# A change to a kernel

A Trainium2 kernel in raw Bass. Each change is traced through the code before it is run; then its result is given, and at the end why.

## The inputs

The reference program's inputs, by name, type and shape:

~~~text
x: float32 [4, 1024, 512]
cond_2048: float32 [4, 1024]
cond_1024: float32 [4, 512]
L0_cond_norm1_g: float32 [512]
L0_cond_norm1_b: float32 [512]
L0_cond_norm2_g: float32 [512]
L0_cond_norm2_b: float32 [512]
L0_cond_Wx: float32 [1024, 512]
L0_cond_bx: float32 [1024]
L0_cond_Wz: float32 [1024, 512]
L0_cond_bz: float32 [1024]
L0_cond_Wf: float32 [512, 1024]
L0_cond_bf: float32 [512]
L0_cond_Wada: float32 [1536, 1024]
L0_cond_bada: float32 [1536]
L0_cond_Wc1: float32 [1024, 1024]
L0_cond_bc1: float32 [1024]
L0_cond_Wc2: float32 [1024, 1024]
L0_cond_bc2: float32 [1024]
L0_cond_Wdbc1: float32 [96, 1024]
L0_cond_Wdt1: float32 [1024, 64]
L0_cond_bdt1: float32 [1024]
L0_cond_Alog1: float32 [1024, 16]
L0_cond_Dp1: float32 [1024]
L0_cond_Wdbc2: float32 [96, 1024]
L0_cond_Wdt2: float32 [1024, 64]
L0_cond_bdt2: float32 [1024]
L0_cond_Alog2: float32 [1024, 16]
L0_cond_Dp2: float32 [1024]
~~~

## The kernel

This version passes the check below. Parts that the changes do not touch are left out, as marked.

~~~python
import math
import concourse.bass as bass
from concourse import mybir
from contextlib import ExitStack
fp32 = mybir.dt.float32
ALU = mybir.AluOpType
ACT = mybir.ActivationFunctionType
B, S, D, E, N, R = 4, 1024, 512, 1024, 16, 64
P = 128
TC = 512
NC = B * S // TC
DT = D // P
ET = E // P
KE = E // P
TB = TC // P
RD = R + 2 * N
LOW = -40.0
EPS = 1e-5
PA, PBZ, PZD, PDP, PBX, NP_ = 0, N, N + 1, N + 2, N + 3, N + 4
NU = 2 * B * ET
def setup_kernel(nc, t, scratch):
    with ExitStack() as ctx:
        def sb(name, shape):
            return ctx.enter_context(nc.sbuf_tensor(name, shape, fp32))
        def sem(name):
            return ctx.enter_context(nc.semaphore(name))
        ident, par = t["ident"], t["par_sb"]
# ... lines 28 to 53 left out
        ps = [ctx.enter_context(nc.psum_tensor(f"ps{i}", [P, TC], fp32)) for i in range(8)]
# ... lines 55 to 79 left out
        def xn_tile(c, d):
            return xn2[:, TB * c:TB * (c + 1), d * P:(d + 1) * P]
        NF = 2 * ET
        FA = 2
        FX = 8
        FN = FX - 1
# ... lines 86 to 88 left out
            def load_small():
                for n, src, m in ((0, "g1", 0), (1, "b1", 0), (2, "bada", 0), (3, "bada", 1), (6, "bada", 2)):
                    sp.dma_start(rows[:, n, :], t[src][m * D:(m + 1) * D].partition_broadcast(B)).then_inc(rows_in, 16)
                sp.dma_start(bz[:], t["bz"]).then_inc(fold_in, 16)
                sp.dma_start(wdbc[:], t["wdbcT"]).then_inc(fold_in, 16)
                sp.dma_start(par[:], t["par"]).then_inc(fold_in, 16)
                for n, name in enumerate(("g2", "b2")):
                    sp.dma_start(cols[:, n, :], t[name]).then_inc(cols_in, 16)
                sp.dma_start(bfb[:], t["bf"].partition_broadcast(P)).then_inc(cols_in, 16)
            def gain_round_trip():
                sp.wait_ge(row_step, 5)
                sp.dma_start(scratch["gs"], rows[:, 4:6, :]).then_inc(gs_out, 16)
                sp.dma_start(scratch["gate"], rows[:, 6, :]).then_inc(gs_out, 16)
                sp.wait_ge(gs_out, 32)
                sp.dma_start(gs[:].rearrange("p b m d -> p (b m d)"),
                             scratch["gs"].rearrange("b m d -> (b m d)").partition_broadcast(P)).then_inc(gs_in, 16)
            def store_tokens(c):
                sp.wait_ge(xnt_ready, DT * (c + 1))
                for d in range(DT):
                    sp.dma_start(scratch["xn"][c, :, d, :].rearrange("p (j t) -> p j t", j=TB),
                                 xn_tile(c, d)).then_inc(xnt_first[c] if c < 2 else xnt_out, 16)
            def store_folded(g):
                sp.wait_ge(wczt_ready, g + 1)
                sp.dma_start(scratch["wz"][g], wczt[:, g % 2, :]).then_inc(wcz_out[g % 2], 16)
            def store_projection(d, c):
                sp.wait_ge(dbo_ready[d], c + 1)
                sp.dma_start(scratch["dl"][d, c], dbo[0:R, d, :]).then_inc(dbo_out[d], 16)
                sp.dma_start(scratch["bc"][d, c // 2, :, c % 2 * TC:(c % 2 + 1) * TC],
                             dbo[R:RD, d, :]).then_inc(dbo_out[d], 16)
            def load_first_units():
                for k in range(2):
                    sp.wait_ge(wcz_out[k], 16)
                    sp.dma_start(wz0[:, k, :], scratch["wz"][k]).then_inc(unit_in[k], 16)
                    sp.dma_start(wdt[:, k, :], t["wdtT"][k]).then_inc(unit_in[k], 16)
            def load_first_products():
                sp.wait_ge(dbo_out[0], 64)
                sp.wait_ge(ones_ready, 1)
                for h in range(2):
                    sp.dma_start(dl[0:R, h * TC:(h + 1) * TC], scratch["dl"][0, h]).then_inc(dl_in, 16)
                sp.dma_start(dl[R:R + N, :], scratch["bc"][0, 0, 0:N, :]).then_inc(dl_in, 16)
                for i in range(BR):
                    sp.dma_start(bst[:, i, :], scratch["bc"][0, 0, POOLED[i], :].partition_broadcast(P)).then_inc(b_in[i], 16)
# ... lines 131 to 171 left out
        def _(pool):
            nc.gpsimd.memset(ident[:], 0.0).then_inc(id_ready, 1)
            pool.wait_ge(id_ready, 1)
            nc.gpsimd.affine_select(out=ident[:], in_=ident[:], compare_op=ALU.not_equal, fill=1.0, base=0,
# ... lines 176 to 206 left out
        def _(act):
            act.dma_start(wz[:], t["Wz"]).then_inc(wz_in, 16)
            nc.scalar.preload_act_table_set("natural_log_exp_and_others")
            act.wait_ge(cc_step, 1)
            nc.scalar.activation(cc[:], cc[:], ACT.Exp, scale=-1.0).then_inc(cc_step, 1)
            act.wait_ge(cc_step, 2)
            nc.scalar.activation(cc[:], cc[:], ACT.Ln, bias=1.0).then_inc(cc_step, 1)
            act.wait_ge(cc_step, 3)
            nc.scalar.activation(cc[:], cc[:], ACT.Exp, scale=-1.0).then_inc(cc_step, 1)
            act.wait_ge(fold_in, 48)
            nc.scalar.activation(par[:, :, :, PA:PA + N].rearrange("p a e n -> p (a e) n"),
# ... lines 218 to 220 left out
            def transposed_tokens(c):
                for d in range(DT):
                    act.wait_ge(xnt_mm, DT * c + d + 1)
                    nc.scalar.activation(xn_tile(c, d), ps[7][:].rearrange("p (j t) -> p j t", j=TB), ACT.Identity,
                                         scale=cols[:, 0, d:d + 1], bias=cols[:, 1, d:d + 1]).then_inc(xnt_ready, 1)
            def normalised(c):
                act.wait_ge(off_ready, c + 1)
                if c == 0:
                    act.wait_ge(ada_mm, 3)
                for j in range(TB):
                    nc.scalar.activation(xn2[:, TB * c + j, :], xin[:, c % 2, j, :], ACT.Identity, scale=rs[:, 1, j:j + 1],
                                         bias=off[:, j:j + 1]).then_inc(n2_ready, 1)
            for f in range(NF + 1):
# ... lines 234 to 237 left out
                if f < NF:
                    act.wait_ge(fold_mm, f + 1)
                    if f >= 2:
                        act.wait_ge(wczt_mm, f - 1)
                    nc.scalar.activation(wcz[:, f % 2, :], ps[f % 2][:], ACT.Copy).then_inc(wcz_ready, 1)
                    act.wait_ge(bias_mm, f + 1)
                    bcz = par[:, f // ET, f % ET, PBZ:PBZ + 1]
                    nc.scalar.activation(bcz, ps[4][:, f:f + 1], ACT.Identity, bias=bcz).then_inc(bcz_ready, 1)
                if f >= 1:
                    act.wait_ge(wczt_mm, f)
                    if f >= 3:
                        act.wait_ge(wcz_out[(f - 1) % 2], 16 * ((f - 1) // 2))
                    nc.scalar.activation(wczt[:, (f - 1) % 2, :], ps[2 + (f - 1) % 2][:], ACT.Copy).then_inc(wczt_ready, 1)
                if f == ET:
                    nc.scalar.activation(wproj[:, 0].rearrange("p a r -> p (a r)"), ps[5][:, 0:DT * RD],
                                         ACT.Copy).then_inc(proj_ready[0], 1)
                    nc.scalar.activation(dbias[:, 0:1], ps[5][0:RD, DT * RD:DT * RD + 1],
                                         ACT.Copy).then_inc(proj_ready[0], 1)
                    act.wait_ge(proj_ready[0], 2)
                if FX <= f < FX + 2:
# ... lines 258 to 335 left out
        def _(pe):
# ... lines 337 to 366 left out
            def transpose_tokens(c, d):
                pe.wait_ge(n2_ready, TB * (c + 1))
                if c + d > 0:
                    pe.wait_ge(xnt_ready, DT * c + d)
                for j in range(TB):
                    last = nc.tensor.matmul(ps[7][:, j * P:(j + 1) * P], xn2[:, TB * c + j, d * P:(d + 1) * P],
                                            ident[:], start=True, stop=True, is_transpose=True)
                last.then_inc(xnt_mm, 1)
            def project(d, c, bank):
                for k in range(DT):
                    last = nc.tensor.matmul(bank[0:RD, :], wproj[:, d, k, :], xn_tile(c, k),
                                            start=(k == 0), stop=(k == DT - 1))
                last.then_inc(dbc_mm[d], 1)
            pe.wait_ge(wz_in, 16)
            pe.wait_ge(id_ready, 2)
            for f in range(NF + 1):
# ... lines 383 to 388 left out
                for k in range(KE):
                    if f < NF:
                        last = nc.tensor.matmul(ps[f % 2][:], wct[:, f % 2, k, :], wz[:, k, :],
                                                start=(k == 0), stop=(k == KE - 1))
                        if k == KE - 1:
# ... lines 394 to 402 left out
                if f < NF:
                    for k in range(KE):
                        last = nc.tensor.matmul(ps[4][:, f:f + 1], wct[:, f % 2, k, :], bz[:, k:k + 1],
                                                start=(k == 0), stop=(k == KE - 1), skip_group_check=True)
                    last.then_inc(bias_mm, 1)
                if FX <= f < FX + 2:
                    c = f - FX
                    pe.wait_ge(proj_ready[0], 2)
                    pe.wait_ge(xnt_ready, DT * (c + 1))
                    if c >= 1:
                        pe.wait_ge(dbo_ready[0], c)
                    project(0, c, ps[5])
            pe.wait_ge(wcz_ready, NF)
            pe.wait_ge(proj_ready[1], 2)
            for c in range(2):
                project(1, c, ps[c % 2])
KINDS = "EVEVAVAPAVAPAPAV"
SCALE_STEPS = {0: (4, 0), 2: (4, 1), 3: (6, 0), 5: (6, 1), 6: (8, 0), 7: (8, 1),
               8: (10, 0), 9: (10, 1), 10: (12, 0), 11: (12, 1), 12: (14, 0), 13: (14, 1)}
SPREAD = [n for n in range(N) if KINDS[n] == "E"]
SEQ = ET * N
HR = 4
DR = 2
BR = 4
KD = R + N + 1
def kind(q):
    return KINDS[q % N]
def before(kinds, q):
    return sum(KINDS.count(x) * (q // N) + KINDS[:q % N].count(x) for x in kinds)
POOLED = [q for q in range(NU * N) if kind(q) in "VP"]
TURNED = [q for q in range(NU * N) if kind(q) in "AE"]
SCALED = [q for q in range(NU * N) if kind(q) == "A"]
def inflow_step(i):
    return max(POOLED[i - DR] + 1, POOLED[i] // N * N - 2)
INFLOWS_AT = {q: [i for i in range(DR, len(POOLED)) if inflow_step(i) == q] for q in range(NU * N)}
def ssm_kernel(nc, t, scratch):
    with ExitStack() as ctx:
        def sb(name, shape):
            return ctx.enter_context(nc.sbuf_tensor(name, shape, fp32))
        def sem(name):
            return ctx.enter_context(nc.semaphore(name))
        ident, par = t["ident"], t["par_sb"]
        cres = sb("cres", [P, N, S])
        bst, dl, xn, wz, wdt = (t[n] for n in ("bst", "dl", "xn0", "wzs", "wdt"))
        hbuf = sb("hbuf", [P, HR, S])
        delta, du = (sb(n, [P, 2, S]) for n in ("delta", "du"))
        soft, ud, yrd, silu, ybuf, dec, dut = (sb(n, [P, S]) for n in (
            "soft", "ud", "yrd", "silu", "ybuf", "dec", "dut"))
        abuf = sb("abuf", [P, 2, S])
        bt = sb("bt", [P, 2, ET, N])
        diag = sb("diag", [P, len(SPREAD), ET, P])
        wf = sb("wf", [P, ET, D])
        wx = sb("wx", [P, D])
        skip, xres, gateb = (sb(n, [P, D]) for n in ("skip", "xres", "gateb"))
        y = ctx.enter_context(nc.psum_tensor("y", [P, S], fp32))
        slot = [ctx.enter_context(nc.psum_tensor(f"slot{i}", [P, S], fp32)) for i in range(2)]
        mbw = ctx.enter_context(nc.psum_tensor("mb", [P, S], fp32))
        mb = [mbw[:, 0:TC], mbw[:, TC:S]]
        b_in, unit_in, xn_in, dl_in, ones_ready = (t[n] for n in ("b_in", "unit_in", "xn_in", "dl_in", "ones_ready"))
        c_in = [sem(f"c_in{n}") for n in range(N)]
        last_in = sem("last_in")
        rest_in, early_in, tile6_in, rest_step, rest_ready, tail_step, tail_ready = (sem(n) for n in (
            "rest_in", "early_in", "tile6_in", "rest_step", "rest_ready", "tail_step", "tail_ready"))
        wx_in, wf_in, yf_in, yp_in, gate_in, si_in = (sem(n) for n in (
            "wx_in", "wf_in", "yf_in", "yp_in", "gate_in", "si_in"))
        y_out, yg_out, out_out, si_out = (sem(n) for n in ("y_out", "yg_out", "out_out", "si_out"))
        turned, bt_mm, dut_mm, scaled, bt_ready, dut_ready = (sem(n) for n in (
            "turned", "bt_mm", "dut_mm", "scaled", "bt_ready", "dut_ready"))
        dps_mm, z_mm, mx_mm, ytr_mm, ud_mm, summed, proj_mm = (sem(n) for n in (
            "dps_mm", "z_mm", "mx_mm", "ytr_mm", "ud_mm", "summed", "proj_mm"))
        soft_step, soft_ready, ud_ready, decay_ready, y_read, sig_step, sig_ready = (sem(n) for n in (
            "soft_step", "soft_ready", "ud_ready", "decay_ready", "y_read", "sig_step", "sig_ready"))
        delta_ready, du_ready, scanned, dve_prod, silu_ready, gated, proj_read = (sem(n) for n in (
            "delta_ready", "du_ready", "scanned", "dve_prod", "silu_ready", "gated", "proj_read"))
        pool_b, pool_prod, res_step, out_ready = (sem(n) for n in ("pool_b", "pool_prod", "res_step", "out_ready"))
        diag_ready = [sem(f"diag_ready{i}") for i in range(len(SPREAD))]
        xc_in, pj_in, dbc_mm, dbc_ready, dbc_out = (sem(n) for n in (
            "xc_in", "pj_in", "dbc_mm", "dbc_ready", "dbc_out"))
        block = ctx.enter_context(nc.Block())
        xc = wf[:, 0:DT, :]
        wproj = wf[:, DT:DT + 2, :].rearrange("p a d -> p (a d)")[:, 0:2 * DT * RD].rearrange(
            "p (a k r) -> p a k r", a=2, k=DT)
        dbias = wf[0:RD, DT:DT + 2, :].rearrange("p a d -> p (a d)")[:, 2 * DT * RD:2 * DT * RD + 2]
        dbc = wf[0:RD, DT + 2:DT + 4, :]
        TAIL = (B - 1) * ET
        def backward(k):
            return k // ET % 2 == 1
        def wtile(k):
            return k % (2 * ET)
        def pair(k):
            return k // (2 * ET) * ET + k % ET
        def half(h):
            return slice(h * TC, (h + 1) * TC)
        def gates(k):
            return k > 0 and backward(k - 1)
        def has_mx(k):
            return not gates(k) and k % (2 * ET) != 0
        def mx_index(k):
            return k // (2 * ET) * ET + (ET - 1 if backward(k) else k % ET - 1)
        def z_step(k):
            return 9 if gates(k) else 7
        def projection_of(k):
            return (k // (2 * ET) - 1) * ET + k % ET if gates(k) and k >= 2 * ET else None
        def dbc_job(k):
            return k - ET - 1 if ET < k < ET + 1 + NC - 2 else None
        def z_bank(k, h):
            return mb[h] if k > 0 else y[:, half(h)]
        def wait_scanned_out(eng, q):
            if kind(q) == "V":
                eng.wait_ge(dve_prod, before("V", q + 1))
            else:
                eng.wait_ge(scanned, q + 1)
        def wait_product(eng, q):
            if kind(q) == "V":
                eng.wait_ge(dve_prod, before("V", q + 1))
            else:
                eng.wait_ge(pool_prod, before("PAE", q + 1))
        def yp_tile(i):
            return (ybuf if i < TAIL - 1 else soft)[:].rearrange("p (e t) -> p e t", e=ET)
        def gated_tile(e):
            if e < DT:
                return xn[:, e // 2, e % 2 * 2:e % 2 * 2 + 2, :].rearrange("p a t -> p (a t)")
            return (delta[:, 0, :], du[:, 0, :], ud[:], ybuf[:])[e - DT]
        def skip_tile(i):
            if i == TAIL - 1:
                return wz[:, 0, :]
            return skip[:] if i < TAIL else cres[:, i - TAIL, 0:D]
        def x_tile(i):
            if i == TAIL - 1:
                return wx[:]
            return xres[:] if i < TAIL else cres[:, i - TAIL, D:2 * D]
        def tail_bank(i):
            j = i - TAIL
            if j in (2, 3):
                return slot[1][:, half(j - 2)]
            if j in (4, 5):
                return y[:, half(j - 4)]
            return mb[j % 2]
        def wait_loaded(eng, i):
            if i == TAIL - 1:
                eng.wait_ge(last_in, 48)
            else:
                eng.wait_ge(yp_in, 48 * (i + 1))
        @block.sync
        def _(sp):
            def load_weights(k):
                sp.dma_start(wz[:, k % 2, :], scratch["wz"][wtile(k)]).then_inc(unit_in[k % 2], 16)
                sp.dma_start(wdt[:, k % 2, :], t["wdtT"][wtile(k)]).then_inc(unit_in[k % 2], 16)
            def load_dl(g):
                if g >= 2:
                    sp.wait_ge(dbc_out, 128 * (g // 2))
                for h in range(2):
                    sp.dma_start(dl[0:R, half(h)], scratch["dl"][g % 2, g // 2 * 2 + h]).then_inc(dl_in, 16)
                sp.dma_start(dl[R:R + N, :], scratch["bc"][g % 2, g // 2, 0:N, :]).then_inc(dl_in, 16)
            def load_tokens(b, h):
                sp.dma_start(xn[:, h], scratch["xn"][2 * b + h]).then_inc(xn_in[h], 16)
            def load_b(i):
                q = POOLED[i]
                g = q // SEQ
                sp.dma_start(bst[:, i % BR, :],
                             scratch["bc"][g % 2, g // 2, q % N, :].partition_broadcast(P)).then_inc(b_in[i % BR], 16)
            def load_c(g, n):
                sp.dma_start(cres[:, n, :],
                             scratch["bc"][g % 2, g // 2, N + n, :].partition_broadcast(P)).then_inc(c_in[n], 16)
            def load_gate(b):
                sp.dma_start(gateb[:], scratch["gate"][b].partition_broadcast(P)).then_inc(gate_in, 16)
            def load_forward_y(k):
                if k < NU - 1 and projection_of(k) is not None:
                    sp.wait_ge(proj_mm, projection_of(k) + 1)
                elif 2 * ET <= k < NU - 1:
                    sp.wait_ge(proj_mm, projection_of(k - ET) + 1)
                if pair(k) > 0:
                    sp.wait_ge(yg_out, 16 * pair(k))
                sp.wait_ge(y_out, 16 * (pair(k) + 1))
                sp.dma_start(ybuf[:], scratch["yf"][pair(k)]).then_inc(yf_in, 16)
            def load_outcome(i, landed):
                sp.dma_start(skip_tile(i), scratch["xs"][i // TB, :, i % TB, :]).then_inc(landed, 16)
                sp.dma_start(x_tile(i), t["x"][i // TB, :, i % TB, :]).then_inc(landed, 16)
            def load_gated(i, landed):
                sp.dma_start(yp_tile(i), scratch["yg"][i // ET].rearrange("e p t -> p e t")[
                    :, :, i % ET * P:(i % ET + 1) * P]).then_inc(landed, 16)
            def store_gated(k):
                sp.wait_ge(gated, pair(k) + 1)
                sp.dma_start(scratch["yg"][k // (2 * ET), k % ET], ybuf[:]).then_inc(yg_out, 16)
            def store_result(i):
                sp.wait_ge(out_ready, i + 1)
                sp.dma_start(t["out"][i // TB, :, i % TB, :], skip_tile(i)).then_inc(out_out, 16)
            def load_last_gated(e):
                k = NU - ET + e
                sp.wait_ge(yg_out, 16 * (pair(k) + 1))
                sp.dma_start(gated_tile(e), scratch["yg"][B - 1, e]).then_inc(early_in if e < ET - 2 else tile6_in, 16)
            def store_dbc(j):
                c = j + 2
                for d in range(2):
                    sp.wait_ge(dbc_ready, 2 * j + d + 1)
                    sp.dma_start(scratch["dl"][d, c], dbc[0:R, d, :]).then_inc(dbc_out, 16)
                    sp.dma_start(scratch["bc"][d, c // 2, :, c % 2 * TC:(c % 2 + 1) * TC],
                                 dbc[R:RD, d, :]).then_inc(dbc_out, 16)
            for n in range(3):
                load_c(0, n)
            for k in range(NU):
# ... lines 604 to 606 left out
                for c in range(N):
# ... lines 608 to 635 left out
                    if k == NU - 1 and c == 0:
# ... lines 637 to 640 left out
                        sp.wait_ge(decay_ready, N * k)
                        sp.wait_ge(pool_b, before("VP", N * k))
                        sp.wait_ge(dut_mm, 2 * k)
                        for tile in range(ET - 2):
# ... lines 645 to 699 left out
        def _(pe):
            def delta_product(k):
                pe.wait_ge(unit_in[k % 2], 32 * (k // 2 + 1))
                pe.wait_ge(dl_in, 48 * (k // ET + 1))
                for h in range(2):
                    if k >= 2 and has_mx(k - 2):
                        pe.wait_ge(silu_ready, 2 * mx_index(k - 2) + h + 1)
                    elif k >= 2 and dbc_job(k - 2) is not None:
                        pe.wait_ge(dbc_ready, 2 * dbc_job(k - 2) + h + 1)
                    elif k >= 2 and h == 0 and projection_of(k - 2) is not None:
                        pe.wait_ge(proj_read, projection_of(k - 2) + 1)
                    elif k >= 1:
                        pe.wait_ge(dut_ready, 2 * k - 1 + h)
                    nc.tensor.matmul(mb[h], wdt[:, k % 2, :], dl[:, half(h)], start=True, stop=True).then_inc(dps_mm, 1)
            def z_part(k, h, ks):
                if 0 in ks:
                    pe.wait_ge(xn_in[h], 16 * (k // (2 * ET) + 1))
                    if k > 0 and gates(k - 1):
                        pe.wait_ge(gated, pair(k - 2) + 1)
                    elif k > 0:
                        pe.wait_ge(delta_ready, k + 1)
                for i in ks:
                    last = nc.tensor.matmul(z_bank(k, h), wz[:, k % 2, i * P:(i + 1) * P], xn[:, h, i, :],
                                            start=(i == 0), stop=(i == DT - 1))
                if DT - 1 in ks:
                    last.then_inc(z_mm, 1)
            def mx_part(k, h, ks):
                if 0 in ks:
                    pe.wait_ge(wx_in, 16 * (mx_index(k) + 1))
                    pe.wait_ge(dut_ready, 2 * (k + 1) + h + 1)
                for i in ks:
                    last = nc.tensor.matmul(mb[h], wx[:, i * P:(i + 1) * P], xn[:, h, i, :],
                                            start=(i == 0), stop=(i == DT - 1))
                if DT - 1 in ks:
                    last.then_inc(mx_mm, 1)
            def skip_terms(k):
                pe.wait_ge(ud_ready, 2 * k + 2)
                if k > 0:
                    pe.wait_ge(y_read, k)
                else:
                    pe.wait_ge(du_ready, 2)
                for j in range(ET):
                    last = nc.tensor.matmul(y[:, j * P:(j + 1) * P], ud[:, j * P:(j + 1) * P], ident[:],
                                            start=(j % TB == 0), stop=False, is_transpose=True, skip_group_check=True)
                last.then_inc(ud_mm, 1)
            def sum_chunk(q):
                wait_product(pe, q)
                for j in range(ET):
                    last = nc.tensor.matmul(y[:, j * P:(j + 1) * P], hbuf[:, q % HR, j * P:(j + 1) * P], ident[:],
                                            start=False, stop=(q % N == N - 1), is_transpose=True,
                                            skip_group_check=True)
                last.then_inc(summed, 1)
            def turn_inflow(q):
                a = before("A", q)
                pe.wait_ge(scaled, 2 * (a + 1))
                wait_scanned_out(pe, q - 2)
                for j in range(ET):
                    last = nc.tensor.matmul(slot[q % 2][:, j * P:(j + 1) * P], abuf[:, a % 2, j * P:(j + 1) * P],
                                            ident[:], start=True, stop=True, is_transpose=True)
                last.then_inc(turned, 1)
            def spread_inflow(q):
                pe.wait_ge(dut_ready, 2 * (q // N) + 2)
                i = SPREAD.index(q % N)
                pe.wait_ge(diag_ready[i], q // SEQ + 1)
                if q >= 2:
                    wait_scanned_out(pe, q - 2)
                for j in range(ET):
                    last = nc.tensor.matmul(slot[q % 2][:, j * P:(j + 1) * P], dut[:, j * P:(j + 1) * P], diag[:, i, j, :],
                                            start=True, stop=True)
                last.then_inc(turned, 1)
            def turn_b(g):
                bank = mb[0] if g > 0 else slot[1]
                if g > 0:
                    pe.wait_ge(du_ready, 2 * ET * g + 1)
                pe.wait_ge(dl_in, 48 * (g + 1))
                for j in range(ET):
                    last = nc.tensor.matmul(bank[:, j * N:(j + 1) * N], dl[R:R + N, j * P:(j + 1) * P],
                                            ident[R:R + N, R:R + N], start=True, stop=True, is_transpose=True)
                last.then_inc(bt_mm, 1)
            def turn_du(k, h):
                pe.wait_ge(du_ready, 2 * k + h + 1)
                if h == 0 and k % ET == 0 and k > 0:
                    pe.wait_ge(bt_ready, k // ET + 1)
                for j in range(TB):
                    last = nc.tensor.matmul(mb[h][:, j * P:(j + 1) * P],
                                            du[:, k % 2, (TB * h + j) * P:(TB * h + j + 1) * P], ident[:],
                                            start=True, stop=True, is_transpose=True)
                last.then_inc(dut_mm, 1)
            def transpose_y(k):
                pe.wait_ge(y_read, k + 1)
                pe.wait_ge(yf_in, 16 * (pair(k) + 1))
                for h in range(2):
# ... lines 792 to 797 left out
                    else:
                        pe.wait_ge(scanned, NU * N - 1)
                    bank = mb[h] if k < NU - 1 else slot[0][:, half(h)]
                    for j in range(TB):
                        nc.tensor.matmul(bank[:, j * P:(j + 1) * P], yrd[:, (TB * h + j) * P:(TB * h + j + 1) * P],
                                         ident[:], start=(j == 0), stop=False, is_transpose=True, skip_group_check=True)
                    for j in range(TB):
# ... lines 805 to 808 left out
            def make_dbc(j, d):
                if d == 0:
                    pe.wait_ge(xc_in, 16 * (j + 1))
                    pe.wait_ge(pj_in, 32)
                for i in range(DT):
                    last = nc.tensor.matmul(mb[d][0:RD, :], wproj[:, d, i, :], xc[:, i, :],
                                            start=(i == 0), stop=(i == DT - 1))
                last.then_inc(dbc_mm, 1)
            def project(i, bank, es):
                if 0 in es:
                    wait_loaded(pe, i)
                    pe.wait_ge(wf_in, 16)
                for e in es:
                    last = nc.tensor.matmul(bank, yp_tile(i)[:, e, :], wf[:, e, :], start=(e == 0), stop=(e == ET - 1))
                if ET - 1 in es:
                    last.then_inc(proj_mm, 1)
            def project_last(i, es):
                j = i - TAIL
                if 0 in es:
                    pe.wait_ge(early_in, 16 * (ET - 2))
                    if j < 2:
                        pe.wait_ge(gated, pair(NU - 2) + 1)
                    elif j < 4:
                        pe.wait_ge(dve_prod, before("V", NU * N))
                        pe.wait_ge(scanned, NU * N)
                    elif j < 6:
                        pe.wait_ge(y_read, NU)
                    else:
                        pe.wait_ge(proj_read, i - 5)
                if ET - 2 in es:
                    pe.wait_ge(tile6_in, 16)
                if ET - 1 in es:
                    pe.wait_ge(gated, B * ET)
                for e in es:
                    last = nc.tensor.matmul(tail_bank(i), gated_tile(e)[:, j * P:(j + 1) * P], wf[:, e, :],
                                            start=(e == 0), stop=(e == ET - 1))
                if ET - 1 in es:
                    last.then_inc(proj_mm, 1)
# ... lines 847 to 853 left out
            for k in range(NU):
                e, zs = k % ET, z_step(k)
                new_b = (k + 1) % ET == 0
                for c in range(N):
                    q = N * k + c
                    if kind(q) == "A":
                        turn_inflow(q)
                    elif kind(q) == "E":
                        spread_inflow(q)
                    if c == 3:
                        if k + 1 < NU:
                            delta_product(k + 1)
                        skip_terms(k)
                    if q >= 3:
                        sum_chunk(q - 3)
                    if c == 0 and k > 0 and has_mx(k - 1):
                        mx_part(k - 1, 1, range(2, DT))
                    if c == 0 and k > 0 and dbc_job(k - 1) is not None:
                        pe.wait_ge(dut_ready, 2 * k + 2)
                        make_dbc(dbc_job(k - 1), 1)
                    if c == 0 and k > 0 and projection_of(k - 1) is not None:
                        project(projection_of(k - 1), mb[0], range(ET // 2, ET))
                    if c == 7 and gates(k):
                        transpose_y(k - 1)
# ... lines 878 to 895 left out
                        pe.wait_ge(dut_ready, 2 * NU)
                    if k == NU - 1 and 1 <= c <= 4:
                        project(projection_of(k), mb[1], range(2 * (c - 1), 2 * c))
                    if k == NU - 1 and 9 <= c <= 14:
                        for i in range(TAIL, TAIL + 2):
                            project_last(i, (c - 9,))
                    if k == NU - 1 and c == 15:
                        for i in range(TAIL, TAIL + 2):
                            project_last(i, (ET - 2,))
            for q in range(NU * N - 3, NU * N):
                sum_chunk(q)
            project_last(TAIL + 2, range(ET - 1))
            transpose_y(NU - 1)
            project_last(TAIL + 3, range(ET - 1))
            for i in range(TAIL, TAIL + 4):
                project_last(i, (ET - 1,))
            for i in range(TAIL + 4, B * ET):
                project_last(i, range(ET))
        @block.scalar
        def _(act):
            nc.scalar.preload_act_table_set("natural_log_exp_and_others")
            def softplus_start(k):
                if k > 0:
                    act.wait_ge(delta_ready, k)
                if k >= 2 and has_mx(k - 2):
                    act.wait_ge(silu_ready, 2 * mx_index(k - 2) + 2)
                act.wait_ge(dps_mm, 2 * k + 2)
                nc.scalar.activation(soft[:], mbw[:], ACT.Abs).then_inc(soft_step, 1)
                act.wait_ge(soft_step, 2 * k + 1)
                nc.scalar.activation(soft[:], soft[:], ACT.Exp, scale=-1.0).then_inc(soft_step, 1)
            def softplus_end(k):
                act.wait_ge(soft_step, 2 * k + 2)
                nc.scalar.activation(soft[:], soft[:], ACT.Ln, bias=1.0).then_inc(soft_ready, 1)
            def skip_half(k, h):
                f = wtile(k)
                act.wait_ge(z_mm, 2 * k + h + 1)
                if k > 0:
                    act.wait_ge(ud_mm, k)
                nc.scalar.activation(ud[:, half(h)], z_bank(k, h), ACT.Identity, scale=par[:, f // ET, f % ET, PDP:PDP + 1],
                                     bias=par[:, f // ET, f % ET, PZD:PZD + 1]).then_inc(ud_ready, 1)
            def sigmoid_half(k, h):
                i = 2 * mx_index(k) + h
                act.wait_ge(mx_mm, i + 1)
                nc.scalar.activation(soft[:, half(h)], mb[h], ACT.Relu,
                                     bias=par[:, 0, k % ET, PBX:PBX + 1]).then_inc(sig_step, 1)
                act.wait_ge(sig_step, 3 * i + 1)
                nc.scalar.activation(soft[:, half(h)], soft[:, half(h)], ACT.Exp, scale=-1.0).then_inc(sig_step, 1)
                act.wait_ge(sig_step, 3 * i + 2)
                nc.scalar.activation(soft[:, half(h)], soft[:, half(h)], ACT.Ln, scale=math.exp(-LOW),
                                     bias=1.0).then_inc(sig_step, 1)
                act.wait_ge(sig_step, 3 * i + 3)
                nc.scalar.activation(soft[:, half(h)], soft[:, half(h)], ACT.Exp, scale=-1.0).then_inc(sig_ready, 1)
            def copy_y(k):
                act.wait_ge(summed, N * (k + 1))
                if k > 0 and backward(k - 1):
                    act.wait_ge(ytr_mm, 2 * pair(k - 1) + 2)
                elif k > 0:
                    act.wait_ge(y_out, 16 * (pair(k - 1) + 1))
                nc.scalar.activation(yrd[:], y[:], ACT.Copy).then_inc(y_read, 1)
            def scale_half(q, h):
                a, g, n = before("A", q), q // SEQ, q % N
                act.wait_ge(dut_ready, 2 * (q // N) + h + 1)
                act.wait_ge(bt_ready, g + 1)
                if a >= 2:
                    act.wait_ge(turned, before("AE", SCALED[a - 2] + 1))
                for j in range(TB * h, TB * h + TB):
                    last = nc.scalar.activation(abuf[:, a % 2, j * P:(j + 1) * P], dut[:, j * P:(j + 1) * P],
                                                ACT.Copy, scale=bt[:, g % 2, j, n:n + 1])
                last.then_inc(scaled, 1)
            def copy_bt(g):
                act.wait_ge(bt_mm, g + 1)
                bank = mb[0] if g > 0 else slot[1]
                nc.scalar.activation(bt[:, g % 2].rearrange("p e n -> p (e n)"), bank[:, 0:ET * N],
                                     ACT.Copy).then_inc(bt_ready, 1)
            def make_diagonal(g, i):
                n = SPREAD[i]
                act.wait_ge(bt_ready, g + 1)
                if g > 0:
                    act.wait_ge(turned, before("AE", (g * ET - 1) * N + n + 1))
                for j in range(ET):
                    last = nc.scalar.activation(diag[:, i, j, :], ident[:], ACT.Copy, scale=bt[:, g % 2, j, n:n + 1])
                last.then_inc(diag_ready[i], 1)
            def copy_dut(k, h):
                act.wait_ge(dut_mm, 2 * k + h + 1)
                if k > 0:
                    act.wait_ge(turned, before("AE", (k - 1) * N + SPREAD[-1] + 1))
                if k > 0:
                    act.wait_ge(scaled, len(SCALE_STEPS) * k - 1 + h)
                nc.scalar.activation(dut[:, half(h)], mb[h], ACT.Copy).then_inc(dut_ready, 1)
            def evict_dbc(j, d):
                act.wait_ge(dbc_mm, 2 * j + d + 1)
                if j > 0:
                    act.wait_ge(dbc_out, 64 * j)
                nc.scalar.activation(dbc[:, d, :], mb[d][0:RD, :], ACT.Identity,
                                     bias=dbias[:, d:d + 1]).then_inc(dbc_ready, 1)
            softplus_start(0)
            softplus_end(0)
            copy_bt(0)
            for h in range(2):
                skip_half(0, h)
            for h in range(2):
                copy_dut(0, h)
            for i in range(len(SPREAD)):
                make_diagonal(0, i)
            for k in range(NU):
                f, zs = wtile(k), z_step(k)
                new_b = (k + 1) % ET == 0
                for c in range(N):
                    q = N * k + c
                    if c == 0:
                        act.wait_ge(delta_ready, k + 1)
                    if kind(q) in "AE":
                        if before("AE", q) > 0:
                            act.wait_ge(scanned, TURNED[before("AE", q) - 1] + 1)
                        decays = dec[:]
                    else:
                        if q >= 2:
                            wait_scanned_out(act, q - 2)
                        elif q == 1:
                            act.wait_ge(bt_ready, 1)
                        decays = slot[q % 2][:]
                    nc.scalar.activation(decays, delta[:, k % 2, :], ACT.Exp,
                                         scale=par[:, f // ET, f % ET, PA + c:PA + c + 1]).then_inc(decay_ready, 1)
                    if c == 0 and k > 0 and k % ET == 0:
                        make_diagonal(k // ET, 1)
                    if c in SCALE_STEPS:
                        scale_half(N * k + SCALE_STEPS[c][0], SCALE_STEPS[c][1])
                    if c == 1 and k > 0 and has_mx(k - 1):
                        sigmoid_half(k - 1, 1)
                    if c in (0, 1) and k > 0 and dbc_job(k - 1) is not None:
                        evict_dbc(dbc_job(k - 1), c)
                    if c == 2 and k > 0:
                        copy_y(k - 1)
                    if k + 1 < NU:
                        if c == 4:
                            softplus_start(k + 1)
                        if c == 5:
                            softplus_end(k + 1)
                        if c in (zs + 2, zs + 4):
                            skip_half(k + 1, (c - zs - 2) // 2)
                        if c == zs + 4 and new_b:
                            copy_bt((k + 1) // ET)
                        if c == 14 and new_b:
                            make_diagonal((k + 1) // ET, 0)
                        if c == zs + 5:
                            copy_dut(k + 1, 0)
                        if c == min(zs + 7, N - 1):
                            copy_dut(k + 1, 1)
                    if c == 15 and has_mx(k):
                        sigmoid_half(k, 0)
            copy_y(NU - 1)
        @block.gpsimd
        def _(pool):
            def inflow(i):
                q = POOLED[i]
                k = q // N
                pool.wait_ge(b_in[i % BR], 16 * (i // BR + 1))
                pool.wait_ge(du_ready, 2 * k + 2)
                nc.gpsimd.tensor_tensor(bst[:, i % BR, :], bst[:, i % BR, :], du[:, k % 2, :], ALU.mult).then_inc(pool_b, 1)
            def product(q):
                pool.wait_ge(c_in[q % N], 16 * (q // SEQ + 1))
                pool.wait_ge(scanned, q + 1)
                nc.gpsimd.tensor_tensor(hbuf[:, q % HR, :], hbuf[:, q % HR, :], cres[:, q % N, :],
                                        ALU.mult).then_inc(pool_prod, 1)
            def finish_result(i):
                pool.wait_ge(proj_read, i + 1)
                pool.wait_ge(gate_in, 16 * (i // ET + 1))
                nc.gpsimd.tensor_tensor(skip_tile(i), skip_tile(i), gateb[:], ALU.mult).then_inc(res_step, 1)
                pool.wait_ge(res_step, i + 1)
                wait_loaded(pool, i)
                nc.gpsimd.tensor_tensor(skip_tile(i), skip_tile(i), x_tile(i), ALU.add).then_inc(out_ready, 1)
            for i in range(DR):
                inflow(i)
            for k in range(NU):
# ... lines 1070 to 1088 left out
        def _(dve):
            def finish_delta(k):
                dve.wait_ge(soft_ready, k + 1)
                if k >= 2:
                    dve.wait_ge(decay_ready, N * (k - 1))
                nc.vector.scalar_tensor_tensor(out=delta[:, k % 2, :], in0=mbw[:], scalar=0.0, in1=soft[:],
                                               op0=ALU.max, op1=ALU.add).then_inc(delta_ready, 1)
            def inflow_half(k, h):
                f = wtile(k)
                dve.wait_ge(ud_ready, 2 * k + h + 1)
                dve.wait_ge(delta_ready, k + 1)
                if k >= 2:
                    dve.wait_ge(pool_b, before("VP", N * (k - 1)))
                    dve.wait_ge(dut_mm, 2 * (k - 1))
                nc.vector.scalar_tensor_tensor(out=du[:, k % 2, half(h)], in0=z_bank(k, h),
                                               scalar=par[:, f // ET, f % ET, PBZ:PBZ + 1],
                                               in1=delta[:, k % 2, half(h)], op0=ALU.add, op1=ALU.mult).then_inc(du_ready, 1)
            def silu_half(k, h):
                dve.wait_ge(sig_ready, 2 * mx_index(k) + h + 1)
                if h == 0:
                    stored = k // (2 * ET) * (ET - 1) + (ET - 1 if backward(k) else k % ET - 1)
                    if stored > 0:
                        dve.wait_ge(si_out, 16 * stored)
                nc.vector.scalar_tensor_tensor(out=silu[:, half(h)], in0=mb[h],
                                               scalar=par[:, 1, k % ET, PBX:PBX + 1],
                                               in1=soft[:, half(h)], op0=ALU.add, op1=ALU.mult).then_inc(silu_ready, 1)
            def gate_y(k):
                b, e = k // (2 * ET), k % ET
                if e > 0:
                    dve.wait_ge(si_in, 16 * ((ET - 1) * b + e))
                else:
                    dve.wait_ge(silu_ready, 2 * mx_index(k) + 2)
                bank = mbw if k < NU - 1 else slot[0]
                dve.wait_ge(ytr_mm, 2 * pair(k) + 2)
                nc.vector.tensor_tensor(ybuf[:], bank[:], silu[:], ALU.mult).then_inc(gated, 1)
            def read_projection(i, bank):
                dve.wait_ge(proj_mm, i + 1)
                wait_loaded(dve, i)
                nc.vector.tensor_tensor(skip_tile(i), bank, skip_tile(i), ALU.add).then_inc(proj_read, 1)
# ... lines 1128 to 1130 left out
            for k in range(NU):
                zs = z_step(k)
                step = -1 if backward(k) else 1
                for c in range(N):
                    q = N * k + c
                    dve.wait_ge(decay_ready, q + 1)
                    if kind(q) in "AE":
                        dve.wait_ge(turned, before("AE", q + 1))
                        decays, inflows = dec, slot[q % 2]
                    else:
                        dve.wait_ge(pool_b, before("VP", q + 1))
                        decays, inflows = slot[q % 2], bst[:, before("VP", q) % BR, :]
                    if q >= HR:
# ... lines 1144 to 1147 left out
                    if kind(q) == "V":
                        dve.wait_ge(scanned, q + 1)
                        dve.wait_ge(c_in[c], 16 * (q // SEQ + 1))
                        nc.vector.tensor_tensor(hbuf[:, q % HR, :], slot[q % 2][:], cres[:, c, :],
                                                ALU.mult).then_inc(dve_prod, 1)
# ... lines 1153 to 1174 left out
def build(nc, t):
    with ExitStack() as ctx:
        scratch = {
            "gs": nc.dram_tensor("gs_s", (B, 2, D), fp32).ap(),
            "gate": nc.dram_tensor("gate_s", (B, D), fp32).ap(),
            "wz": nc.dram_tensor("wz_s", (2 * ET, P, D), fp32).ap(),
            "xn": nc.dram_tensor("xn_s", (NC, P, DT, TC), fp32).ap(),
            "dl": nc.dram_tensor("dl_s", (2, NC, R, TC), fp32).ap(),
            "bc": nc.dram_tensor("bc_s", (2, B, 2 * N, S), fp32).ap(),
            "xs": nc.dram_tensor("xs_s", (NC, P, TB, D), fp32).ap(),
            "yf": nc.dram_tensor("yf_s", (B * ET, P, S), fp32).ap(),
            "si": nc.dram_tensor("si_s", (B * ET, P, S), fp32).ap(),
            "yg": nc.dram_tensor("yg_s", (B, ET, P, S), fp32).ap(),
            "wproj": nc.dram_tensor("wproj_s", (P, 2 * DT * RD), fp32).ap(),
            "dbias": nc.dram_tensor("dbias_s", (RD, 2), fp32).ap(),
        }
        t["ident"] = ctx.enter_context(nc.sbuf_tensor("ident", [P, P], fp32))
        t["par_sb"] = ctx.enter_context(nc.sbuf_tensor("par", [P, 2, ET, NP_], fp32))
        for name, shape in (("xn0", [P, 2, DT, TC]), ("bst", [P, BR, S]), ("dl", [KD, S]),
                            ("wzs", [P, 2, D]), ("wdt", [KD, 2, P])):
            t[name] = ctx.enter_context(nc.sbuf_tensor(name, shape, fp32))
        for name in ("dl_in", "ones_ready"):
            t[name] = ctx.enter_context(nc.semaphore(name))
        for name, count in (("b_in", BR), ("unit_in", 2), ("xn_in", 2)):
            t[name] = [ctx.enter_context(nc.semaphore(f"{name}{i}")) for i in range(count)]
        setup_kernel(nc, t, scratch)
        ssm_kernel(nc, t, scratch)
def kernel(**inputs):
# ... lines 1203 to 1206 left out
    def tiles(m):
        return m.reshape(m.shape[0] // P, P, *m.shape[1:]).swapaxes(0, 1)
# ... lines 1209 to 1233 left out
    for name, v in arrays.items():
        v = np.ascontiguousarray(v)
        feed[f"in_{name}"] = v
        t[name] = nc.dram_tensor(f"in_{name}", v.shape, mybir.dt.from_np(v.dtype), kind="ExternalInput").ap()
    t["out"] = nc.dram_tensor("out_t", (NC, P, TB, D), fp32, kind="ExternalOutput").ap()
# ... lines 1239 to 1242 left out
~~~

## The check

Each version is built for the chip and then run in the instruction-level simulator with its race detector on. The run must end, and the outputs must be finite and agree with the reference within bounds. A version can fail by a data race, a semaphore race, a deadlock, NaN or inf, wrong values, a read of memory that it has not written, or a refusal by the build. The simulator fills memory that was never written with NaN and refuses most reads of bytes that still belong to an earlier tile.

## Change 1, to the kernel above

~~~diff
--- before.py
+++ after.py
@@ -416,9 +416,9 @@
             pe.wait_ge(proj_ready[1], 2)
             for c in range(2):
                 project(1, c, ps[c % 2])
-KINDS = "EVEVAVAPAVAPAPAV"
-SCALE_STEPS = {0: (4, 0), 2: (4, 1), 3: (6, 0), 5: (6, 1), 6: (8, 0), 7: (8, 1),
-               8: (10, 0), 9: (10, 1), 10: (12, 0), 11: (12, 1), 12: (14, 0), 13: (14, 1)}
+KINDS = "VEVEVAVAPAVAPAPA"
+SCALE_STEPS = {2: (5, 0), 3: (5, 1), 5: (7, 0), 6: (7, 1), 7: (9, 0), 8: (9, 1),
+               9: (11, 0), 10: (11, 1), 11: (13, 0), 12: (13, 1), 13: (15, 0), 14: (15, 1)}
 SPREAD = [n for n in range(N) if KINDS[n] == "E"]
 SEQ = ET * N
 HR = 4
~~~

### Trace

1. The diff has two adjacent changes.
 - `KINDS` goes from "EVEVAVAPAVAPAPAV" to "VEVEVAVAPAVAPAPA". E moves to 1, 3; A to 5, 7, 9, 11, 13, 15; V to 0, 2, 4, 6, 10; P to 8, 12, 14. The counts stay at E 2, A 6, V 5, P 3. This touches `SPREAD`, `POOLED`, `TURNED`, `SCALED`, `INFLOWS_AT`, the `slot` banks, `bst`, `dec`, and the thresholds of `turned`, `scaled`, `pool_b`, `dve_prod` and `pool_prod`.
 - `SCALE_STEPS` now has keys 2, 3, 5, 6, 7, 8, 9, 10, 11, 12, 13, 14, still 12 entries. This touches `abuf` and `scaled` on the scalar queue.

2. First chunks, `slot` banks. q=0 is now V, so ACT writes `slot[0][:]` with neither branch of `if q >= 2 ... elif q == 1` waiting. Does anything still use slot[0]? In the printed lines before that, k=0 uses mb for delta, `y` for z, and `slot[1]` for `turn_b(0)`. Nothing printed in this block uses slot[0] earlier.

 q=1 is now E, so `act.wait_ge(bt_ready, 1)` for slot[1] is no longer reached. PE writes slot[1] in `spread_inflow(1)` instead. That waits `diag_ready[0]` >= 1, which comes from `make_diagonal(0, 0)` after its own `act.wait_ge(bt_ready, g + 1)`. The read of slot[1] by `copy_bt(0)` is therefore complete, and the bank is free.

 q=2 is V: ACT waits `dve_prod` >= before("V", 1) = 1, which is the product that reads slot[0]. q=3 is E: PE waits `scanned` >= 2. Both are ordered.

3. `abuf` in the first trip. Scale (5,0) and (5,1) run at steps 2 and 3, giving `scaled` = 2. `turn_inflow(5)` needs 2*(0+1) = 2, so it can go. (7,0) and (7,1) run at 5 and 6, giving 4, which is what `turn_inflow(7)` needs.

 (9,0) runs at step 7 with a=2 and waits `turned` >= before("AE", 6) = 3, the E, E and A(5) turns. These need nothing from a later ACT step. ACT step 9 waits for `scanned` of q=7, which needs `scaled` 4, already issued at step 6. No cycle arises up to here.

4. Who increments `scaled`, and who waits on it? The printed increment is `last.then_inc(scaled, 1)` in `scale_half`, on the scalar queue. The waits are in `turn_inflow` and, on the scalar queue itself, in `copy_dut`: `act.wait_ge(scaled, len(SCALE_STEPS) * k - 1 + h)`.

 So `copy_dut` waits for increments of its own queue, and these must have been issued before it. The Trainium skill states that the ScalarE queue is strict FIFO, so a later `scale_half` cannot overtake the wait.

5. Trip k=0. `gates(0)` is false, so `zs = z_step(0)` = 7. `copy_dut(k + 1, 0)` runs at c == zs+5 = 12. Its threshold is 12*1 - 1 + 0 = 11.

 Within step 12, `if c in SCALE_STEPS: scale_half(...)` comes before `copy_dut`, so that step counts. New keys up to 12 are 2, 3, 5, 6, 7, 8, 9, 10, 11, 12: ten halves. `scaled` can be at most 10. The eleventh increment comes from key 13, `(15, 0)`, issued one step later on the same queue, behind the blocked wait.

 The old table had keys 0, 2, 3, 5, 6, 7, 8, 9, 10, 11, 12 up to step 12: eleven, exactly the threshold. The loss of the key at 0 (the shift by one) is what leaves it short.

6. Can another engine fill the gap? The name `scaled` is incremented only by `scale_half`, and its printed callers are on ACT. The left-out ACT lines (218 to 220, 234 to 237, 258 to 335) belong to the setup kernel, while `scaled` is made in `ssm_kernel`. The ssm ACT block is printed in full, so no other ACT increment exists.

 ACT stops at k=0, c=12. `decay_ready` stays at 13, DVE stops at q=13 on `decay_ready`, and PE waits for `scaled` = 12 at `turn_inflow(15)` at the latest. Nothing frees them.

7. The other trips. For a gating k, zs = 9 and `copy_dut(k+1, 0)` sits at c=14, where all 12 halves are issued; the threshold 11 is met. For h=1, c = min(zs+7, 15) = 14 or 15, with threshold 12 and 12 halves issued. Only h=0 with zs=7 fails, and k=0 is already such a trip.

8. Remaining places. `SPREAD[-1]` = 3 gives a `turned` threshold of 2 for k+1 = 1, reached early. `inflow_step(2)` = max(0+1, -2) = 1, and POOLED[2] = 4, so that inflow is not late. Parts of the PE, pool and DVE loops are left out and are not judged. No shape or space changes, since `len(SPREAD)` stays 2.

9. Weighing: the wait at step 5 is certain on every schedule, since the engine waits for its own later instruction in its first trip. No race is shown before it in steps 2 and 3. The forecast is a deadlock on the scalar queue at k=0, c=12, in `copy_dut(1, 0)`.

Verdict before the run: it deadlocks (chance of passing: 2 in 100).

### Result

The version deadlocked.

~~~text
DeadlockException: Deadlock detected!
simulate(): machine quiescent with 8 timeline(s) still parked — deadlock:
  Core 0: ACT waits for an instruction of its own.
  Core 0: ACT is stuck at I-22518 (Activation, kernel.py:984): scaled (Sem197) is 10 and must be >= 11. ACT I-22527 (Activation, kernel.py:962) would add 1, but comes 6 instructions after this wait, on the same engine; 757 more instructions would add to it.
  Core 0: SP is stuck at I-1777 (DMACopy, kernel.py:562): scanned (Sem216) is 13 and must be >= 15. DVE I-36043 (TensorScalarPtr, kernel.py:1146) would add 1, but comes 1 instruction after I-36042, where DVE is stuck; 1010 more instructions would add to it.
  Core 0: PE is stuck at I-4190 (EventSemaphore, just before kernel.py:757): scaled (Sem197) is 10 and must be >= 12. ACT I-22527 (Activation, kernel.py:962) would add 1, but comes 6 instructions after I-22518, where ACT is stuck; 757 more instructions would add to it.
  Core 0: DVE is stuck at I-36042 (EventSemaphore, just before kernel.py:1146): decay_ready (Sem210) is 13 and must be >= 14. ACT I-22520 (Activation, kernel.py:1017) would add 1, but comes 1 instruction after I-22518, where ACT is stuck; 1010 more instructions would add to it.
  Core 0: PL is stuck at I-32191 (TensorTensor, kernel.py:1058): scanned (Sem216) is 13 and must be >= 14. DVE I-36043 (TensorScalarPtr, kernel.py:1146) would add 1, but comes 1 instruction after I-36042, where DVE is stuck; 1010 more instructions would add to it.
~~~

## Trying a fix

Step 5 found it: ACT holds `scaled` at 10 against 11 in `copy_dut(1, 0)`, and key 13's `(15, 0)` lies behind. That half still reads the old `dut`, so the threshold stays; restoring the former step keys puts the eleventh half at step 12.

~~~diff
--- before.py
+++ after.py
@@ -418,6 +418,6 @@
                 project(1, c, ps[c % 2])
 KINDS = "VEVEVAVAPAVAPAPA"
-SCALE_STEPS = {2: (5, 0), 3: (5, 1), 5: (7, 0), 6: (7, 1), 7: (9, 0), 8: (9, 1),
-               9: (11, 0), 10: (11, 1), 11: (13, 0), 12: (13, 1), 13: (15, 0), 14: (15, 1)}
+SCALE_STEPS = {0: (5, 0), 2: (5, 1), 3: (7, 0), 5: (7, 1), 6: (9, 0), 7: (9, 1),
+               8: (11, 0), 9: (11, 1), 10: (13, 0), 11: (13, 1), 12: (15, 0), 13: (15, 1)}
 SPREAD = [n for n in range(N) if KINDS[n] == "E"]
 SEQ = ET * N
~~~

Eleven halves are issued by step 12 and twelve by step 13, so both `copy_dut` thresholds are met. Each first half now waits for a turn one step nearer: `(11, 0)` at step 8 needs chunk 7 turned, whose scales end at step 5, and `(15, 0)` at step 12 needs chunk 11. No printed cycle follows. The left-out PE, pool and SP loops may hold placements tied to the old `KINDS`, which is the main risk. Chance of passing: 77 in 100.

The patched version passed the check.

The pass confirms that eleven halves precede `copy_dut(1, 0)` and that later trips end; the patched version was not run on a chip. The patch cures the fault. `KINDS` and the new chunk numbers stay, and only the later step keys are given up. "One step nearer" holds against the first version; against the failing one, `(5, 0)` and `(7, 0)` move two steps. Moving `copy_dut` past step 13's scale where `zs` is 7 is untested. The forecast's risk guessed at left-out loops.

## Why change 1 failed

An in-order engine cannot pass a wait whose missing increments are all its own later ones; the code and the message give that rule. The Trainium skill, on the tensor engine's clock gate, gives ScalarE as strict FIFO, so a chip would hang too (not run). Before the change, key 0 put the last first half, `(14, 0)`, at step 12, ahead of `copy_dut` in the same step.

The trace in hindsight. Step 5 decided it, and its count holds. Step 6 holds too: PE stops at `turn_inflow(15)`, and no other engine raises `scaled`. The failing run passed the chunks of steps 2 and 3 with no race reported, and left the later trips of step 7 open. The patched version keeps the new `KINDS` and runs to the end, so no second fault showed behind the deadlock, also in the unprinted PE, Pool and DVE lines that step 8 left unjudged.

To carry over. When a table moves work to later steps of an engine's queue, recount, for each wait on that same queue that needs increments from the queue itself, how many of them are issued before it.
